# A change to a kernel

A Trainium2 kernel in raw Bass. Each change is traced through the code before it is run; then its result is given, and at the end why.

## The inputs

From the reference program:

~~~python
kernel_name = 'mk_xattn_seq_d2_seqx_r8_d2b663'
~~~

The reference program's inputs, by name, type and shape:

~~~text
x: float32 [32, 128, 128]
ctx_1024: float32 [32, 128, 128]
itok_BxS_0_255: int32 [32, 128]
mask_BxS2_if1: int32 [32, 128]
L0_xattn_Wq: float32 [128, 128]
L0_xattn_bq: float32 [128]
L0_xattn_Wk: float32 [128, 128]
L0_xattn_bk: float32 [128]
L0_xattn_Wv: float32 [128, 128]
L0_xattn_bv: float32 [128]
L0_xattn_Wo: float32 [128, 128]
L0_xattn_bo: float32 [128]
L0_xattn_ln_gamma: float32 [128]
L0_xattn_ln_beta: float32 [128]
L1_xattn_gamma_q: float32 [128]
L1_xattn_gamma_kv: float32 [128]
L1_xattn_Wq: float32 [128, 128]
L1_xattn_Wk: float32 [128, 128]
L1_xattn_Wv: float32 [128, 128]
L1_xattn_Wo: float32 [128, 128]
~~~

## The kernel

This version passes the check below. Parts that the changes do not touch are left out, as marked.

~~~python
from contextlib import ExitStack
import concourse.bass as bass
from concourse import mybir
ALU = mybir.AluOpType
ACT = mybir.ActivationFunctionType
AX = mybir.AxisListType
F32 = mybir.dt.float32
BF16 = mybir.dt.bfloat16
I32 = mybir.dt.int32
LN_EPS = 1e-5
RMS_EPS = 1.1920929e-07
DEN_EPS = 1e-6
MASKED = -1e9
GROUP = 4
UNROLL = 2 * GROUP
TERMS = 6
RUNS = ((0, 3), (3, 2), (5, 1))
class Step:
    def __init__(self, base, it=None):
        self.base, self.it = base, it
        self.s = base % GROUP
    def b(self, lag):
        return Count(self.base + lag, UNROLL, self.it)
    def g(self, lag):
        return Count(self.base // GROUP + lag, UNROLL // GROUP, self.it)
class Count:
    def __init__(self, first, stride, it):
        self.first, self.stride, self.it = first, stride, it
    def within(self, n):
        return 0 <= self.first < n
    def value(self, times=1, plus=0):
        v = self.first * times + plus
        if self.it is None:
            return max(v, 0)
        assert v > 0
        return v + self.it * (self.stride * times)
    def half(self):
        return Count(self.first // 2, self.stride // 2, self.it)
def xattn_kernel(nc, x, xT_in, ctx, cT_in, idx, mask, w_qk, w_rest, cols_in, rows_in, out):
    B, S, D = x.shape
    H = 16
    HD = D // H
    T = H // 2
    NG = B // GROUP
    GT = GROUP * S
    E_ROWS = TERMS * HD
    MASK_ROW = 2 * E_ROWS
    M_ROW = MASK_ROW + 1
    A_ROWS = MASK_ROW + 1
    B_ROWS = M_ROW + 2
    CH = 4
    SCALE = float(HD) ** -0.5
    FLOOR_SCALE = DEN_EPS * HD
    SETUP_OPS = 14
    P = 128
    assert S == P and D == P and NG >= 8 and NG % 2 == 0
    es = ExitStack()
    with es:
        def sb(name, shape, dt=F32):
            return es.enter_context(nc.sbuf_tensor(name, shape, dt))
        def sem(name):
            return es.enter_context(nc.semaphore(name))
        def sems(name, n):
            return [sem(f"{name}{i}") for i in range(n)]
        q_scr = [nc.dram_tensor(f"q_scr{i}", [TERMS, D, GT], BF16).ap() for i in range(2)]
        k_scr = [nc.dram_tensor(f"k_scr{i}", [TERMS, D, GT], BF16).ap() for i in range(2)]
        ident = sb("ident", [P, P])
        wqk = sb("wqk", [P, 2, P])
        wrest = sb("wrest", [P, 6, P])
        woT, wq1T, wo1T = wrest[:, 3, :], wrest[:, 4, :], wrest[:, 5, :]
        cols = sb("cols", [P, 5])
        rows_bc = sb("rows_bc", [P, 3, P])
        ones = sb("ones", [2, GT], BF16)
        bv_rep = sb("bv_rep", [P, P])
        c0 = sb("c0", [P, P])
        pos = sb("pos", [P, 3])
        m_half = sb("m_half", [P, GROUP])
        eps = sb("eps", [P, GROUP + 2])
        xT = [sb(f"xT{i}", [P, GT]) for i in range(2)]
        cTk = [sb(f"cTk{i}", [P, GT]) for i in range(2)]
        cTv = [sb(f"cTv{i}", [P, GT]) for i in range(2)]
        cg = [sb(f"cg{i}", [P, GROUP, P]) for i in range(2)]
        xres = [sb(f"xres{i}", [P, GROUP, P]) for i in range(2)]
        maskb = [sb(f"maskb{i}", [P, GT], I32) for i in range(2)]
        idxb = [sb(f"idxb{i}", [P, GT], I32) for i in range(2)]
        onehot = [sb(f"onehot{i}", [P, 3, GT]) for i in range(2)]
        keep = sb("keep", [P, GT])
        mrow = sb("mrow", [1, GT], BF16)
        q3 = sb("q3", [P, 3, GT], BF16)
        k3 = sb("k3", [P, 3, GT], BF16)
        rq = sb("rq", [P, GT])
        kf = sb("kf", [P, GT])
        rk = sb("rk", [P, GT])
        qst = [sb(f"qst{i}", [P, T, 2, GT], BF16) for i in range(2)]
        kst = [sb(f"kst{i}", [P, T, GT], BF16) for i in range(2)]
        cssq = [sb(f"cssq{i}", [P, GROUP]) for i in range(2)]
        cms = sb("cms", [P, GROUP])
# ... lines 98 to 138 left out
        def bank(name):
            return es.enter_context(nc.psum_tensor(name, [P, 512], F32))
# ... lines 141 to 145 left out
        ps_sel = bank("ps_sel")
        wqk_in, wrest_in, vec_in, ones_in = sem("wqk_in"), sem("wrest_in"), sem("vec_in"), sem("ones_in")
        rows_ok = sem("rows_ok")
        pool_setup, ones_ok, qst_zero, vpad_ok = sem("pool_setup"), sem("ones_ok"), sem("qst_zero"), sem("vpad_ok")
        wt_ok, bv_ok, c0_ps, c0_ok = sem("wt_ok"), sem("bv_ok"), sem("c0_ps"), sem("c0_ok")
        x_in, ck_in, cv_in, c_in, mask_in = [sems(n, 2) for n in ("x_in", "ck_in", "cv_in", "c_in", "mask_in")]
        idx_in, xres_in = sems("idx_in", 2), sems("xres_in", 2)
        q_ps, q_hi, q_r, q_mid, q_lo = [sem(n) for n in ("q_ps", "q_hi", "q_r", "q_mid", "q_lo")]
        k_ps, k_f, k_hi, k_r, k_mid, k_lo = [sem(n) for n in ("k_ps", "k_f", "k_hi", "k_r", "k_mid", "k_lo")]
        keep_ok, mrow_ok = sem("keep_ok"), sem("mrow_ok")
        q_written, k_written = sem("q_written"), sem("k_written")
        q_stacked, k_stacked = sems("q_stacked", 2), sems("k_stacked", 2)
        cssq_ok, cms_ok, crs_ok = sem("cssq_ok"), sem("cms_ok"), sem("crs_ok")
# ... lines 159 to 172 left out
        FIRST, LOOP, LAST = -2 * GROUP, UNROLL, B + GROUP
        LOOPS = (B - 2 * GROUP - LOOP) // UNROLL
        def run(eng, step):
            for n in range(FIRST, LOOP):
                step(Step(n))
            with eng.Fori(0, LOOPS) as it:
                for s in range(UNROLL):
                    step(Step(LOOP + s, it))
            for n in range(LOOP + LOOPS * UNROLL, LAST):
                step(Step(n))
        def rows_of(tensor, g):
            at = g.value(GROUP)
            part = tensor[at:at + GROUP] if g.it is None else tensor[bass.ds(at, GROUP)]
            return part.rearrange("b s d -> s b d")
        def columns_of(tensor, g):
            at = g.value(GT)
            return tensor[:, at:at + GT] if g.it is None else tensor[:, bass.ds(at, GT)]
        def bcast_of(tensor, g):
            at = g.value(GT)
            flat = tensor.rearrange("(a b) s -> a (b s)", a=1)
            part = flat[:, at:at + GT] if g.it is None else flat[:, bass.ds(at, GT)]
            return part.to_broadcast([P, GT])
        block = es.enter_context(nc.Block())
        @block.sync
        def _(sp):
            sp.dma_start(wqk[:, :, :], w_qk).then_inc(wqk_in, 16)
            def write_q(scr, i):
                t0, n = RUNS[i]
                sp.dma_start(scr[t0:t0 + n].rearrange("t r n -> r t n"),
                             q3[:, i:i + 1, :].to_broadcast([P, n, GT])).then_inc(q_written, 16)
            def write_k(scr, i):
                t0, n = RUNS[i]
                sp.dma_start(scr[t0:t0 + n].rearrange("t r n -> r t n"), k3[:, 0:n, :]).then_inc(k_written, 16)
            def read_q(p):
                for e in range(2):
                    sp.dma_start(qst[p][E_ROWS * e:E_ROWS * (e + 1), :, e, :],
                                 head_rows(q_scr[p], e)).then_inc(q_stacked[p], 16)
            def read_k(p):
                for e in range(2):
                    sp.dma_start(kst[p][E_ROWS * e:E_ROWS * (e + 1), :, :].rearrange("p t n -> p (t n)"),
                                 head_rows(k_scr[p], e)).then_inc(k_stacked[p], 16)
            def copy_mask_row(p):
                sp.dma_start(kst[p][MASK_ROW:MASK_ROW + 1, :, :],
                             mrow[0:1, None, :].to_broadcast([1, T, GT])).then_inc(k_stacked[p], 16)
            def load_idx(g, p):
                sp.dma_start(idxb[p][:, :], bcast_of(idx, g)).then_inc(idx_in[p], 16)
            def load_cTv(g, p):
                sp.dma_start(cTv[p][:, :], columns_of(cT_in, g)).then_inc(cv_in[p], 16)
            def head_rows(scr, e):
                return scr[:, HD * T * e:HD * T * (e + 1), :].rearrange("t (d a) n -> t d (a n)", a=T)
            def load_group(g, p):
                sp.dma_start(xT[p][:, :], columns_of(xT_in, g)).then_inc(x_in[p], 16)
                sp.dma_start(cTk[p][:, :], columns_of(cT_in, g)).then_inc(ck_in[p], 16)
                sp.dma_start(maskb[p][:, :], bcast_of(mask, g)).then_inc(mask_in[p], 16)
            def load_context(g, p):
                sp.dma_start(cg[p][:, :, :], rows_of(ctx, g)).then_inc(c_in[p], 16)
            def step(st):
                s = st.s
                if st.it is None and st.base == FIRST:
                    first, second = Count(0, 0, None), Count(1, 0, None)
                    load_group(first, 0)
                    sp.dma_start(wrest[:, :, :], w_rest).then_inc(wrest_in, 16)
                    load_context(first, 0)
                    sp.wait_ge(ones_ok, 1)
                    for i in range(2):
                        sp.dma_start(qst[i][MASK_ROW:MASK_ROW + 1, :, :, :].rearrange("p t e n -> p (t e) n"),
                                     ones[0:1, None, :].to_broadcast([1, 2 * T, GT])).then_inc(ones_in, 16)
                        sp.dma_start(kst[i][M_ROW:M_ROW + 2, :, :],
                                     ones[0:2, None, :].to_broadcast([2, T, GT])).then_inc(ones_in, 16)
                    sp.wait_ge(q_hi, 1)
                    write_q(q_scr[0], 0)
                    sp.wait_ge(q_mid, 1)
                    write_q(q_scr[0], 1)
                    sp.dma_start(xT[1][:, :], columns_of(xT_in, second)).then_inc(x_in[1], 16)
                    sp.wait_ge(q_lo, 1)
                    write_q(q_scr[0], 2)
                    sp.wait_ge(k_hi, 1)
                    write_k(k_scr[0], 2)
                    sp.wait_ge(q_written, 48)
                    sp.wait_ge(qst_zero, 2)
                    read_q(0)
                    sp.wait_ge(k_mid, 1)
                    write_k(k_scr[0], 1)
                    sp.wait_ge(k_lo, 1)
                    write_k(k_scr[0], 0)
                    sp.dma_start(cTk[1][:, :], columns_of(cT_in, second)).then_inc(ck_in[1], 16)
                    sp.wait_ge(k_written, 48)
                    read_k(0)
                    sp.wait_ge(mrow_ok, 1)
                    copy_mask_row(0)
                    sp.dma_start(maskb[1][:, :], bcast_of(mask, second)).then_inc(mask_in[1], 16)
                    sp.dma_start(rows_bc[:, :, :].rearrange("p a n -> p (a n)"),
                                 rows_in.rearrange("(b a) n -> b (a n)", b=1).to_broadcast([P, 3 * P])).then_inc(rows_ok, 16)
                    load_cTv(first, 0)
                    load_idx(first, 0)
                    load_context(second, 1)
                g = st.g(2)
                if s == 0 and g.first >= 2 and g.within(NG):
                    load_group(g, g.first % 2)
                b, g = st.b(1), st.g(1)
                if b.within(B):
                    qs = qst[(b.first // GROUP) % 2]
                    at = (b.first % GROUP) * S
                    for i, (m, ok) in enumerate(((m_hi, m_hi_ok), (m_lo, m_lo_ok))):
                        if i == 1 and s == 0 and g.within(NG):
                            sp.wait_ge(q_written, g.value(48, 48))
                        sp.wait_ge(ok, b.value(plus=1))
                        sp.dma_start(qs[M_ROW + i:M_ROW + i + 1, :, :, at:at + S].rearrange("p t e n -> p (t e) n"),
                                     m[:, :]).then_inc(m_stacked, 16)
                p, started = g.first % 2, g.first == 0
                if s == 0 and g.within(NG) and not started:
                    sp.wait_ge(k_lo, g.value(plus=1))
                    for i in range(3):
                        write_k(k_scr[p], i)
                    sp.wait_ge(b_ps, g.value(4 * GROUP, -4 * GROUP))
                    read_q(p)
                if s == 1 and g.within(NG) and not started:
                    sp.wait_ge(k_written, g.value(48, 48))
                    read_k(p)
                    sp.wait_ge(mrow_ok, g.value(plus=1))
                    copy_mask_row(p)
                    if g.first >= 2 or g.it is not None:
                        sp.wait_ge(vkv_ps, g.value(GROUP, -GROUP))
                    load_cTv(g, p)
                g = st.g(2)
                if s == 0 and g.first >= 2 and g.within(NG):
                    load_context(g, g.first % 2)
                p = g.first % 2
                started = g.first == 0
                if s == 1 and g.within(NG) and not started:
                    sp.wait_ge(q_lo, g.value(plus=1))
                    for i in range(3):
                        write_q(q_scr[p], i)
                if s == 3 and g.within(NG) and not started:
                    if g.first >= 2:
                        sp.wait_ge(onehot2_ok, g.value(plus=-1))
                        sp.wait_ge(onehot_ok, g.value(plus=-1))
                    load_idx(g, p)
                g = st.g(1)
                if s == 2 and g.within(NG):
                    sp.wait_ge(xb_ok, g.value(GROUP, -GROUP))
                    sp.dma_start(xres[g.first % 2][:, :, :], rows_of(x, g)).then_inc(xres_in[g.first % 2], 16)
# ... lines 315 to 322 left out
        def _(pool):
            setup = [0]
            def alone(ins):
                ins.then_inc(pool_setup, 1)
                setup[0] += 1
                pool.wait_ge(pool_setup, setup[0])
            pool.memset(ones[:, :], 1.0).then_inc(ones_ok, 1)
            pool.memset(qst[1][0:2 * E_ROWS, :, :, :].rearrange("p t e n -> p (t e n)").bitcast(F32), 0.0).then_inc(qst_zero, 1)
            alone(pool.memset(ident[:, :], 0.0))
            alone(pool.affine_select(out=ident[:, :], in_=ident[:, :], compare_op=ALU.not_equal, fill=1.0,
                                     base=0, pattern=[[-1, P]], channel_multiplier=1))
            alone(pool.iota(pos[:, :], pattern=[[-1, 3]], base=1, channel_multiplier=1,
                            allow_small_or_imprecise_dtypes=True))
            alone(pool.memset(eps[:, 0:GROUP], RMS_EPS))
# ... lines 337 to 345 left out
            pool.sem_inc(vpad_ok, 1)
            def power(dst, base, n, ok):
                return pool.tensor_tensor(dst, base, m_half[:, 0:n], ALU.pow).then_inc(ok, 1)
            def step(st):
                s = st.s
# ... lines 351 to 353 left out
                if b.within(B):
# ... lines 355 to 361 left out
                    pool.tensor_tensor(x1[b.first % 4][:, :], t2[:, :], rows_bc[:, 2, :], ALU.add).then_inc(x1_ok, 1)
                if s == 3 and hot and not st.b(-2).within(B):
                    pool.wait_ge(idx_in[hot_g.first % 2], hot_g.half().value(16, 16))
                if hot:
                    p, j = hot_g.first % 2, (0 if s == 3 else 1)
                    hot_j = pool.tensor_scalar(onehot[p][:, j, :], idxb[p][:, :], pos[:, j:j + 1], None, ALU.is_equal)
                    if j == 1:
                        hot_j.then_inc(onehot_ok, 1)
# ... lines 370 to 401 left out
                    pool.wait_ge(mv_ok, b.value(plus=1))
                    pool.tensor_tensor(ve[:, :], mv[:, 1:2], eps[:, GROUP + 1:GROUP + 2], ALU.add).then_inc(ve_ok, 1)
                    pool.wait_ge(nmr_ok, b.value())
                    pool.tensor_tensor(nmu[:, :], zero[:, :], mv[:, 0:1], ALU.subtract).then_inc(nmu_ok, 1)
                    pool.wait_ge(ve_ok, b.value(plus=1))
                    pool.wait_ge(t1_ok, b.value())
                    power(rstd[:, :], ve[:, :], 1, rstd_ok)
                    pool.wait_ge(nmu_ok, b.value(plus=1))
                    pool.wait_ge(rstd_ok, b.value(plus=1))
                    pool.tensor_tensor(nmr[:, :], nmu[:, :], rstd[:, :], ALU.mult).then_inc(nmr_ok, 1)
                g = st.g(2)
                if s == 2 and g.within(NG):
                    pool.wait_ge(k_hi, g.value(plus=1))
                    pool.wait_ge(k_mid, g.value())
                    pool.tensor_tensor(rk[:, :], kf[:, :], k3[:, 0, :], ALU.subtract).then_inc(k_r, 1)
                if s == 3 and g.within(NG):
                    pool.wait_ge(k_mid, g.value(plus=1))
                    pool.tensor_tensor(k3[:, 2, :], rk[:, :], k3[:, 1, :], ALU.subtract).then_inc(k_lo, 1)
                if s == 1 and g.within(NG):
                    pool.wait_ge(q_mid, g.value(plus=1))
                    pool.tensor_tensor(q3[:, 2, :], rq[:, :], q3[:, 1, :], ALU.subtract).then_inc(q_lo, 1)
            run(pool, step)
        @block.tensor
        def _(pe):
            pe.wait_ge(wqk_in, 16)
            def step(st):
                s = st.s
                cur, ahead, after = st.b(0), st.b(2), st.b(-1)
                def scores_kq(c):
                    if not cur.within(B):
                        return
                    p, at = (cur.first // GROUP) % 2, s * S
                    if c == 0:
                        pe.wait_ge(m_stacked, cur.value(32, 32))
                    pe.wait_ge(exp_ok, cur.value(4, c - 1))
                    for i in range(2):
                        t = 2 * c + i
                        last = nc.tensor.matmul(ps_b[c % 2][:, 2 * P * i:2 * P * (i + 1)],
                                                kst[p][0:B_ROWS, t, at:at + S],
                                                qst[p][0:B_ROWS, t, :, at:at + S], start=True, stop=True)
                    last.then_inc(b_ps, 1)
                def scores_qk(c):
                    if not ahead.within(B):
                        return
                    p, at = (ahead.first // GROUP) % 2, (ahead.first % GROUP) * S
                    if c == 0 and ahead.it is None and ahead.first == 0:
                        pe.wait_ge(ones_in, 16 * 4)
                        pe.wait_ge(pool_setup, SETUP_OPS)
                        pe.wait_ge(wt_ok, 1)
                    if c == 0 and at == 0:
                        gh = st.g(1).half()
                        pe.wait_ge(q_stacked[p], gh.value(32, 32))
                        pe.wait_ge(k_stacked[p], gh.value(48, 48))
                    if c == 0:
                        pe.wait_ge(m_hi_ok, ahead.value())
                        pe.wait_ge(m_lo_ok, ahead.value())
                    else:
                        pe.wait_ge(a_max, ahead.value(4, 0 if c == 1 else c - 1))
                    for h in range(4 * c, 4 * c + 4):
                        t, e = h // 2, h % 2
                        last = nc.tensor.matmul(ps_a[c % 2][:, (h % 4) * P:(h % 4 + 1) * P],
                                                qst[p][0:A_ROWS, t, e, at:at + S],
                                                kst[p][0:A_ROWS, t, at:at + S], start=True, stop=True)
                    last.then_inc(a_ps, 1)
                def max_rows():
                    if ahead.within(B):
                        pe.wait_ge(a_max, ahead.value(4, 4))
                        nc.tensor.matmul(ps_a[0][0:H, 0:P], negmax[:, :], ident[:, :], start=True, stop=True).then_inc(mT_ps, 1)
                def values():
                    if not cur.within(B):
                        return
                    pe.wait_ge(v_ok, cur.value(plus=1))
                    if cur.it is None and cur.first == 0:
                        pe.wait_ge(c0_ok, 1)
                    pe.wait_ge(y_ok, cur.value())
                    for half in range(2):
                        pe.wait_ge(exp_ok, cur.value(4, 2 * half + 2))
                        for e in range(2):
                            for j in range(4):
                                h = 8 * half + 2 * j + e
                                last = nc.tensor.matmul(ps_tok[32 * j:32 * j + 32, P * half:P * (half + 1)],
                                                        vpad[cur.first % 2][:, h, :],
                                                        probs[cur.first % 2][:, h // 4, (h % 4) * P:(h % 4 + 1) * P],
                                                        start=(e == 0), stop=(e == 1))
                    last.then_inc(pv_ps, 1)
                def to_tokens():
                    if after.within(B):
                        pe.wait_ge(pvs_ok, after.value(plus=1))
                        for half in range(2):
                            last = nc.tensor.transpose(ps_tok[:, P * half:P * (half + 1)], pvs[:, half, :], ident[:, :])
                        last.then_inc(tok_ps, 1)
                def to_features():
                    if after.within(B):
                        pe.wait_ge(on_ok, after.value(plus=1))
                        nc.tensor.transpose(ps_tok[:, 0:P], on[:, :], ident[:, :]).then_inc(onT_ps, 1)
                def out_proj0():
                    if after.within(B):
                        pe.wait_ge(onT_ok, after.value(plus=1))
                        nc.tensor.matmul(ps_tok[:, 0:P], onT[:, :], woT, start=True, stop=True).then_inc(wo_ps, 1)
                def l1_transpose():
                    b = st.b(-2)
                    if b.within(B):
                        pe.wait_ge(x1_ok, b.value(plus=1))
                        pe.wait_ge(out_ok, b.value(plus=-1))
                        nc.tensor.transpose(ps_l1[:, 0:P], x1[b.first % 4][:, :], ident[:, :]).then_inc(x1T_ps, 1)
                def l1_query():
                    b = st.b(-2)
                    if b.within(B):
                        pe.wait_ge(x1T_ok, b.value(plus=1))
                        nc.tensor.matmul(ps_l1[:, 0:P], x1T[:, :], wq1T, start=True, stop=True).then_inc(q1_ps, 1)
                def select(which, done):
                    b = st.b(-2 - which)
                    if not b.within(B):
                        return
                    i = b.first % GROUP
                    if which == 0:
                        if i == 0:
                            pe.wait_ge(onehot_ok, st.g(0).value(plus=1))
                            pe.wait_ge(onehot2_ok, st.g(0).value(plus=1))
                        pe.wait_ge(prodv_ok, b.value())
                        pe.wait_ge(kv1_ok, b.value(plus=1))
                    else:
                        pe.wait_ge(prodk_ok, b.value(plus=1))
                    for j in range(3):
                        last = nc.tensor.matmul(ps_sel[:, P * j:P * (j + 1)],
                                                onehot[(b.first // GROUP) % 2][:, j, i * S:(i + 1) * S],
                                                kv1[b.first % 4][:, P * which:P * (which + 1)], start=True, stop=True)
                    last.then_inc(done, 1)
                def l1_out_transpose():
                    b = st.b(-3)
                    if b.within(B):
                        pe.wait_ge(o1_ok, b.value(plus=1))
                        if st.b(-2).within(B):
                            pe.wait_ge(q1_ok, st.b(-2).value(plus=1))
                        else:
                            pe.wait_ge(out_ok, b.value())
                        nc.tensor.transpose(ps_l1[:, 0:P], o1[:, :], ident[:, :]).then_inc(o1T_ps, 1)
                def l1_out_proj():
                    b = st.b(-3)
                    if b.within(B):
                        pe.wait_ge(o1T_ok, b.value(plus=1))
                        nc.tensor.matmul(ps_l1[:, 0:P], o1T[:, :], wo1T, start=True, stop=True).then_inc(wo1_ps, 1)
                def project_ctx():
                    b = st.b(1)
                    if not b.within(B):
                        return
                    i, p = b.first % GROUP, (b.first // GROUP) % 2
                    gb = Step(st.base - 1, st.it).g(2)
                    if s == 1 and gb.within(NG):
                        pe.wait_ge(q_r, gb.value(plus=1))
                    elif s == 2 and gb.within(NG):
                        pe.wait_ge(k_f, gb.value(plus=1))
                    else:
                        pe.wait_ge(kv1_ok, b.value())
                    if i == 0:
                        gh = Count(b.first // GROUP, UNROLL // GROUP, b.it).half()
                        pe.wait_ge(cv_in[p], gh.value(16, 16))
                    nc.tensor.matmul(ps_prep[:, 0:3 * P], cTv[p][:, i * S:(i + 1) * S],
                                     wrest[:, 0:3, :], start=True, stop=True).then_inc(vkv_ps, 1)
                def group_piece():
                    g = st.g(2)
                    if s > 1 or not g.within(NG):
                        return
                    p = g.first % 2
                    if st.b(1).within(B):
                        pe.wait_ge(kv1_ok, st.b(1).value(plus=1))
                    early = st.it is None and st.base < 0
                    k_bank = ps_l1 if early else ps_prep
                    if s == 0:
                        pe.wait_ge(x_in[p], g.half().value(16, 16))
                        pe.wait_ge(q_r, g.value())
                        nc.tensor.matmul(ps_prep[:, :], wqk[:, 0, :], xT[p][:, :], start=True, stop=True).then_inc(q_ps, 1)
                    else:
                        pe.wait_ge(ck_in[p], g.half().value(16, 16))
                        pe.wait_ge(k_f, g.value())
                        nc.tensor.matmul(k_bank[:, :], wqk[:, 1, :], cTk[p][:, :], start=True, stop=True).then_inc(k_ps, 1)
                if st.it is None and st.base == -1:
                    pe.wait_ge(bv_ok, 1)
                    nc.tensor.matmul(ps_tok[:, 0:P], bv_rep[:, :], woT, start=True, stop=True).then_inc(c0_ps, 1)
                to_tokens()
                scores_kq(0)
                scores_qk(0)
                scores_kq(1)
                scores_qk(1)
                to_features()
                l1_transpose()
                select(1, selv_ps)
                scores_kq(2)
                out_proj0()
                l1_query()
                scores_qk(2)
                scores_kq(3)
                select(0, selk_ps)
                scores_qk(3)
                vkv_first = s < 2 or (st.it is None and st.base == -1)
                if vkv_first:
                    project_ctx()
                l1_out_transpose()
                values()
                l1_out_proj()
                max_rows()
                if not vkv_first:
                    project_ctx()
                group_piece()
            run(pe, step)
        @block.scalar
        def _(act):
            with nc.allow_non_contiguous_dma("five numbers a partition, once"):
                act.dma_start(cols[:, :], cols_in).then_inc(vec_in, 16)
            act.wait_ge(vec_in, 16)
            act.activation(bv_rep[:, :], cols[:, 2:3].to_broadcast([P, P]), ACT.Copy).then_inc(bv_ok, 1)
            def scale_weights():
                act.wait_ge(wrest_in, 16)
                kv = wrest[:, 1:3, :].rearrange("p a n -> p (a n)")
                act.activation(kv, kv, ACT.Copy, scale=cols[:, 4:5])
                act.activation(wq1T, wq1T, ACT.Copy, scale=cols[:, 3:4]).then_inc(wt_ok, 1)
            def step(st):
                s = st.s
                cur = st.b(0)
                g2 = st.g(2)
                def exps(c):
                    if cur.within(B):
                        act.wait_ge(b_ps, cur.value(4, c + 1))
                        if c == 0:
                            act.wait_ge(pv_ps, cur.value(plus=-1))
                        act.activation(probs[cur.first % 2][:, c, :], ps_b[c % 2][:, :], ACT.Exp, scale=SCALE).then_inc(exp_ok, 1)
                def context_rows():
                    b = st.b(1)
                    if b.within(B):
                        if b.it is None and b.first == 0:
                            act.wait_ge(vpad_ok, 1)
                        act.wait_ge(vkv_ps, b.value(plus=1))
                        act.wait_ge(pv_ps, b.value(plus=-1))
                        v = vpad[b.first % 2][:, :, :].rearrange("p (t e) c -> p t e c", e=2)
                        src = ps_prep[:, 0:P].rearrange("p (t e d) -> p t e d", e=2, d=HD)
                        act.activation(v[:, :, 0, 0:HD], src[:, :, 0, :], ACT.Copy)
                        act.activation(v[:, :, 1, HD:2 * HD], src[:, :, 1, :], ACT.Copy).then_inc(v_ok, 1)
                    b = st.b(1)
                    if b.within(B):
                        gb = Count(b.first // GROUP, UNROLL // GROUP, b.it)
                        act.wait_ge(crs_ok, gb.value(plus=1))
                        act.wait_ge(selv_ps, b.value(plus=-3))
                        act.activation(kv1[b.first % 4][:, :], ps_prep[:, P:3 * P], ACT.Copy,
                                       scale=crs[gb.first % 2][:, b.first % GROUP:b.first % GROUP + 1]).then_inc(kv1_ok, 1)
                if st.it is None and st.base == FIRST + 3:
                    scale_weights()
                exps(0)
                b = st.b(-1)
                if b.within(B):
                    act.wait_ge(onT_ps, b.value(plus=1))
                    act.wait_ge(wo_ps, b.value())
                    act.activation(onT[:, :], ps_tok[:, 0:P], ACT.Copy).then_inc(onT_ok, 1)
                exps(1)
                b = st.b(-2)
                if b.within(B):
                    act.wait_ge(x1T_ps, b.value(plus=1))
                    act.wait_ge(q1_ps, b.value())
                    act.activation(x1T[:, :], ps_l1[:, 0:P], ACT.Copy).then_inc(x1T_ok, 1)
                exps(2)
                if s == 3 and g2.within(NG):
                    act.wait_ge(k_r, g2.value(plus=1))
                    act.activation(k3[:, 1, :], rk[:, :], ACT.Copy).then_inc(k_mid, 1)
                b = st.b(-2)
                if b.within(B):
                    act.wait_ge(x1_ok, b.value(plus=1))
                    act.wait_ge(floor_ok, b.value())
                    act.wait_ge(xssq_ok, b.value())
                    act.activation(sq_x[:, :], x1[b.first % 4][:, :], ACT.Square, scale=(FLOOR_SCALE / D) ** 0.5, accum_out=xssq[:, :]).then_inc(xssq_ok, 1)
                b = st.b(-2)
                if b.within(B):
                    act.wait_ge(q1_ps, b.value(plus=1))
                    act.wait_ge(prodk_ok, b.value())
                    act.activation(q1[:, :], ps_l1[:, 0:P], ACT.Copy).then_inc(q1_ok, 1)
                if s == 1 and g2.within(NG):
                    act.wait_ge(q_r, g2.value(plus=1))
                    act.activation(q3[:, 1, :], rq[:, :], ACT.Copy).then_inc(q_mid, 1)
                exps(3)
                if s == 2 and g2.within(NG):
                    act.wait_ge(k_f, g2.value(plus=1))
                    act.wait_ge(k_written, g2.value(48))
                    act.activation(k3[:, 0, :], kf[:, :], ACT.Copy).then_inc(k_hi, 1)
                if s < 2:
                    context_rows()
                b = st.b(-3)
                if b.within(B):
                    act.wait_ge(o1T_ps, b.value(plus=1))
                    act.wait_ge(wo1_ps, b.value())
                    act.activation(o1T[:, :], ps_l1[:, 0:P], ACT.Copy).then_inc(o1T_ok, 1)
                if cur.within(B):
                    act.wait_ge(pv_ps, cur.value(plus=1))
                    act.wait_ge(tok_ps, cur.value())
                    act.activation(pvs[:, :, :].rearrange("p a n -> p (a n)"), ps_tok[:, 0:2 * P], ACT.Copy).then_inc(pvs_ok, 1)
                b = st.b(2)
# ... lines 695 to 707 left out
                if b.within(B):
                    gb = Count(b.first // GROUP, UNROLL // GROUP, b.it)
                    p, i = gb.first % 2, b.first % GROUP
                    if i == 0:
# ... lines 712 to 715 left out
                if s == 0 and g2.within(NG):
                    act.wait_ge(q_ps, g2.value(plus=1))
                    act.wait_ge(q_written, g2.value(48))
                    act.activation(q3[:, 0, :], ps_prep[:, :], ACT.Identity, bias=cols[:, 0:1]).then_inc(q_hi, 1)
            run(act, step)
        @block.vector
        def _(dve):
            nc.vector.memset(qst[0][0:2 * E_ROWS, :, :, :].rearrange("p t e n -> p (t e n)").bitcast(F32), 0.0).then_inc(qst_zero, 1)
            dve.wait_ge(vec_in, 16)
            def step(st):
                s = st.s
                ahead = st.b(2)
                g2 = st.g(2)
                if st.it is None and st.base == -1:
                    dve.wait_ge(c0_ps, 1)
                    dve.wait_ge(rows_ok, 16)
                    nc.vector.tensor_tensor(c0[:, :], ps_tok[:, 0:P], rows_bc[:, 0, :], ALU.add).then_inc(c0_ok, 1)
                def maxima(c):
                    if ahead.within(B):
                        dve.wait_ge(a_ps, ahead.value(4, c + 1))
                        if c == 0:
                            dve.wait_ge(mT_ps, ahead.value())
                        nc.vector.tensor_reduce(negmax[:, 4 * c:4 * c + 4], ps_a[c % 2][:, :].rearrange("p (h k) -> p h k", h=4),
                                                AX.X, ALU.max, negate=True).then_inc(a_max, 1)
                def max_low():
                    if ahead.within(B):
                        dve.wait_ge(m_hi_ok, ahead.value(plus=1))
                        dve.wait_ge(m_stacked, ahead.value(32))
                        nc.vector.tensor_tensor(m_lo[:, :], ps_a[0][0:H, 0:P], m_hi[:, :], ALU.subtract).then_inc(m_lo_ok, 1)
                a, b, c = st.b(-1), st.b(-2), st.b(-3)
                pair = ps_tok[:, 0:2 * P].rearrange("p (t c) -> p t c", c=32)
                early = st.it is None and st.base < 0
                def masked_k():
                    if s == 2 and g2.within(NG):
                        dve.wait_ge(k_ps, g2.value(plus=1))
                        dve.wait_ge(keep_ok, g2.value(plus=1))
                        dve.wait_ge(k_r, g2.value())
                        k_bank = ps_l1 if early else ps_prep
                        nc.vector.scalar_tensor_tensor(out=kf[:, :], in0=k_bank[:, :], scalar=cols[:, 1:2],
                                                       in1=keep[:, :], op0=ALU.add, op1=ALU.mult).then_inc(k_f, 1)
                def mask_row_and_onehot():
                    if s == 3 and g2.within(NG):
                        g1 = st.g(1)
                        if g1.first >= 0:
                            dve.wait_ge(k_stacked[g1.first % 2], g1.half().value(48, 48))
                        nc.vector.tensor_scalar(mrow[0:1, :], maskb[g2.first % 2][0:1, :], 0.0, MASKED / SCALE, ALU.is_equal, ALU.mult).then_inc(mrow_ok, 1)
                    g = st.g(1)
                    if s == 3 and g.within(NG):
# ... lines 764 to 766 left out
                        dve.wait_ge(selv_ps, g.value(GROUP, -GROUP))
                        nc.vector.tensor_scalar(onehot[g.first % 2][:, 2, :], idxb[g.first % 2][:, :], pos[:, 2:3], None, ALU.is_equal).then_inc(onehot2_ok, 1)
                if early:
                    masked_k()
                if a.within(B):
                    dve.wait_ge(tok_ps, a.value(plus=1))
                    nc.vector.reciprocal(rden[:, :, :], pair[:, :, 16:32:HD]).then_inc(rden_ok, 1)
                if a.within(B):
                    dve.wait_ge(rden_ok, a.value(plus=1))
                    dve.wait_ge(onT_ps, a.value())
                    nc.vector.tensor_tensor(on[:, :].rearrange("p (t e d) -> p t e d", e=2, d=HD),
                                            pair[:, :, 0:16].rearrange("p t (e d) -> p t e d", d=HD),
                                            rden[:, :, :, None].to_broadcast([P, T, 2, HD]), ALU.mult).then_inc(on_ok, 1)
                if c.within(B):
                    dve.wait_ge(den_ok, c.value(plus=1))
                    dve.wait_ge(floor_ok, c.value(plus=1))
                    nc.vector.tensor_scalar(denm[:, :], den[:, :], floor[:, :], None, ALU.max).then_inc(denm_ok, 1)
                maxima(0)
                if c.within(B):
# ... lines 786 to 788 left out
                if c.within(B):
                    dve.wait_ge(rec_ok, c.value(plus=1))
                    nc.vector.tensor_tensor(wn[:, :, :], w48[:, :, :], rec[:, None, :].to_broadcast([P, 3, H]), ALU.mult).then_inc(wn_ok, 1)
                if c.within(B):
                    dve.wait_ge(wn_ok, c.value(plus=1))
                    dve.wait_ge(selv_ps, c.value(plus=1))
                    dve.wait_ge(o1_ok, c.value())
                    nc.vector.tensor_tensor(prodv[:, :, :].rearrange("p j (h d) -> p (j h) d", d=HD),
                                            ps_sel[:, 0:3 * P].rearrange("p (c d) -> p c d", d=HD),
                                            wn[:, :, :].rearrange("p j h -> p (j h)")[:, :, None].to_broadcast([P, 3 * H, HD]),
                                            ALU.mult).then_inc(prodv_ok, 1)
                if s == 1 and g2.within(NG):
                    dve.wait_ge(q_hi, g2.value(plus=1))
                    dve.wait_ge(q_lo, g2.value())
                    nc.vector.scalar_tensor_tensor(out=rq[:, :], in0=ps_prep[:, :], scalar=cols[:, 0:1],
                                                   in1=q3[:, 0, :], op0=ALU.add, op1=ALU.subtract).then_inc(q_r, 1)
                if not early:
                    masked_k()
                if a.within(B):
# ... lines 808 to 815 left out
                if s == 1 and g2.within(NG):
                    dve.wait_ge(mask_in[g2.first % 2], g2.half().value(16, 16))
                    nc.vector.tensor_scalar(keep[:, :], maskb[g2.first % 2][:, :], 0.0, None, ALU.not_equal).then_inc(keep_ok, 1)
                if not early:
                    mask_row_and_onehot()
                if a.within(B):
                    dve.wait_ge(bn_ok, a.value(plus=1))
                    dve.wait_ge(nmu_ok, a.value())
                if b.within(B):
                    dve.wait_ge(selk_ps, b.value(plus=1))
                    dve.wait_ge(q1_ok, b.value(plus=1))
                    nc.vector.tensor_tensor(prodk[:, :, :].rearrange("p (j h) d -> p j (h d)", j=3),
                                            ps_sel[:, 0:3 * P].rearrange("p (j n) -> p j n", j=3),
                                            q1[:, None, :].to_broadcast([P, 3, P]), ALU.mult).then_inc(prodk_ok, 1)
                if a.within(B):
                    nc.vector.bn_aggr(mv[:, :], bn[:, :]).then_inc(mv_ok, 1)
# ... lines 832 to 841 left out
                if c.within(B):
                    gc = Count(c.first // GROUP, UNROLL // GROUP, c.it)
                    dve.wait_ge(wo1_ps, c.value(plus=1))
                    if c.first % GROUP == 0:
# ... lines 846 to 848 left out
                max_low()
                if early:
                    mask_row_and_onehot()
            run(dve, step)
_WEIGHTS = ('L0_xattn_Wv', 'L1_xattn_Wk', 'L1_xattn_Wv', 'L0_xattn_Wo', 'L1_xattn_Wq', 'L1_xattn_Wo')
_COLS = ('L0_xattn_bv', 'L1_xattn_gamma_q', 'L1_xattn_gamma_kv')
_ROWS = ('L0_xattn_bo', 'L0_xattn_ln_gamma', 'L0_xattn_ln_beta')
def kernel(**inputs):
# ... lines 857 to 863 left out
    def heads(w):
        return w.reshape(8, 2, D // 16, -1).transpose(1, 2, 0, 3).reshape(D, -1)
    laid_out = {
        "x": x,
        "xT": x.reshape(-1, D).T,
        "ctx": ctx,
        "ctxT": ctx.reshape(-1, D).T,
        "idx": a['itok_BxS_0_255'],
        "mask": a['mask_BxS2_if1'],
        "w_qk": _np.stack([heads(a['L0_xattn_Wq']).T, heads(a['L0_xattn_Wk']).T], axis=1),
        "w_rest": _np.stack([a[n].T for n in _WEIGHTS], axis=1),
        "cols": _np.concatenate([heads(a['L0_xattn_bq']), heads(a['L0_xattn_bk'])] + [a[n][:, None] for n in _COLS], axis=1),
        "rows": _np.stack([a[n] for n in _ROWS]),
    }
    nc = _bacc.Bacc("TRN2", target_bir_lowering=False, num_devices=1)
    arrays, args = {}, []
    for name, v in laid_out.items():
        v = _np.ascontiguousarray(v)
        arrays[f"in_{name}_dram"] = v
        args.append(nc.dram_tensor(f"in_{name}_dram", v.shape, _mybir.dt.from_np(v.dtype), kind="ExternalInput").ap())
    args.append(nc.dram_tensor("out_0_dram", shape, _mybir.dt.float32, kind="ExternalOutput").ap())
# ... lines 885 to 888 left out
~~~

## The check

Each version is built for the chip and then run in the instruction-level simulator with its race detector on. The run must end, and the outputs must be finite and agree with the reference within bounds. A version can fail by a data race, a semaphore race, a deadlock, NaN or inf, wrong values, a read of memory that it has not written, or a refusal by the build. The simulator fills memory that was never written with NaN and refuses most reads of bytes that still belong to an earlier tile.

## Change 1, to the kernel above

~~~diff
--- before.py
+++ after.py
@@ -231,39 +231,31 @@
                 if st.it is None and st.base == FIRST:
                     first, second = Count(0, 0, None), Count(1, 0, None)
                     load_group(first, 0)
-                    sp.dma_start(wrest[:, :, :], w_rest).then_inc(wrest_in, 16)
                     load_context(first, 0)
-                    sp.wait_ge(ones_ok, 1)
-                    for i in range(2):
-                        sp.dma_start(qst[i][MASK_ROW:MASK_ROW + 1, :, :, :].rearrange("p t e n -> p (t e) n"),
-                                     ones[0:1, None, :].to_broadcast([1, 2 * T, GT])).then_inc(ones_in, 16)
-                        sp.dma_start(kst[i][M_ROW:M_ROW + 2, :, :],
-                                     ones[0:2, None, :].to_broadcast([2, T, GT])).then_inc(ones_in, 16)
+                    load_group(second, 1)
                     sp.wait_ge(q_hi, 1)
                     write_q(q_scr[0], 0)
                     sp.wait_ge(q_mid, 1)
                     write_q(q_scr[0], 1)
-                    sp.dma_start(xT[1][:, :], columns_of(xT_in, second)).then_inc(x_in[1], 16)
                     sp.wait_ge(q_lo, 1)
                     write_q(q_scr[0], 2)
                     sp.wait_ge(k_hi, 1)
                     write_k(k_scr[0], 2)
-                    sp.wait_ge(q_written, 48)
-                    sp.wait_ge(qst_zero, 2)
-                    read_q(0)
+                    sp.dma_start(wrest[:, :, :], w_rest).then_inc(wrest_in, 16)
                     sp.wait_ge(k_mid, 1)
                     write_k(k_scr[0], 1)
                     sp.wait_ge(k_lo, 1)
                     write_k(k_scr[0], 0)
-                    sp.dma_start(cTk[1][:, :], columns_of(cT_in, second)).then_inc(ck_in[1], 16)
+                    sp.wait_ge(q_written, 48)
+                    sp.wait_ge(qst_zero, 2)
+                    read_q(0)
                     sp.wait_ge(k_written, 48)
                     read_k(0)
                     sp.wait_ge(mrow_ok, 1)
                     copy_mask_row(0)
-                    sp.dma_start(maskb[1][:, :], bcast_of(mask, second)).then_inc(mask_in[1], 16)
+                    load_cTv(first, 0)
                     sp.dma_start(rows_bc[:, :, :].rearrange("p a n -> p (a n)"),
                                  rows_in.rearrange("(b a) n -> b (a n)", b=1).to_broadcast([P, 3 * P])).then_inc(rows_ok, 16)
-                    load_cTv(first, 0)
                     load_idx(first, 0)
                     load_context(second, 1)
                 g = st.g(2)
@@ -575,9 +567,12 @@
                         pe.wait_ge(ck_in[p], g.half().value(16, 16))
                         pe.wait_ge(k_f, g.value())
                         nc.tensor.matmul(k_bank[:, :], wqk[:, 1, :], cTk[p][:, :], start=True, stop=True).then_inc(k_ps, 1)
-                if st.it is None and st.base == -1:
+                if st.it is None and st.base == -2:
                     pe.wait_ge(bv_ok, 1)
                     nc.tensor.matmul(ps_tok[:, 0:P], bv_rep[:, :], woT, start=True, stop=True).then_inc(c0_ps, 1)
+                early = st.it is None and st.base < 0
+                if early:
+                    project_ctx()
                 to_tokens()
                 scores_kq(0)
                 scores_qk(0)
@@ -593,14 +588,13 @@
                 scores_kq(3)
                 select(0, selk_ps)
                 scores_qk(3)
-                vkv_first = s < 2 or (st.it is None and st.base == -1)
-                if vkv_first:
+                if s < 2 and not early:
                     project_ctx()
                 l1_out_transpose()
                 values()
                 l1_out_proj()
                 max_rows()
-                if not vkv_first:
+                if s >= 2 and not early:
                     project_ctx()
                 group_piece()
             run(pe, step)
@@ -608,6 +602,12 @@
         def _(act):
             with nc.allow_non_contiguous_dma("five numbers a partition, once"):
                 act.dma_start(cols[:, :], cols_in).then_inc(vec_in, 16)
+            act.wait_ge(ones_ok, 1)
+            for i in range(2):
+                act.dma_start(qst[i][MASK_ROW:MASK_ROW + 1, :, :, :].rearrange("p t e n -> p (t e) n"),
+                              ones[0:1, None, :].to_broadcast([1, 2 * T, GT])).then_inc(ones_in, 16)
+                act.dma_start(kst[i][M_ROW:M_ROW + 2, :, :],
+                              ones[0:2, None, :].to_broadcast([2, T, GT])).then_inc(ones_in, 16)
             act.wait_ge(vec_in, 16)
             act.activation(bv_rep[:, :], cols[:, 2:3].to_broadcast([P, P]), ACT.Copy).then_inc(bv_ok, 1)
             def scale_weights():
~~~

### Trace

1. The diff, hunk by hunk.
 - SP prologue: the `wrest` load moves from second place to after `write_k(k_scr[0], 2)`. The `ones` copies leave SP. `load_group(second, 1)` replaces three separate loads of `xT[1]`, `cTk[1]` and `maskb[1]`. `read_q(0)` moves below the K writes, and `load_cTv(first, 0)` moves above `rows_bc`.
 - PE `c0` matmul: base -1 becomes base -2. It touches `ps_tok`, `bv_rep`, `woT` and `c0_ps`.
 - PE `project_ctx()`: it moves to the head of each early step. It touches `ps_prep`, `cTv[0]`, `wrest[:, 0:3, :]` and `vkv_ps`.
 - PE later calls: `vkv_first` is replaced by `s < 2 and not early` and `s >= 2 and not early`.
 - ACT prologue: it gains `wait_ge(ones_ok, 1)` and four DMAs on `ones_in`.

2. `load_group(second, 1)` raises `x_in[1]`, `ck_in[1]` and `mask_in[1]` by 16 each, as the three removed DMAs did. For g=1, `half()` gives first 0, so the consumers wait for `value(16, 16)` = 16. Slot 1 has no earlier user. Group 3 is the next load of slot 1, and its code is unchanged. No count moves.

3. Does moving `wrest` later deadlock ACT? `scale_weights()` runs at base FIRST+3 = -5 and waits `wrest_in` 16. SP issues `wrest` after waits on `q_hi` 1, `q_mid` 1, `q_lo` 1 and `k_hi` 1. ACT makes `q_hi` at base -8, `q_mid` at -7 and `k_hi` at -6, all before -5. Pool makes `q_lo` after `q_mid`. ACT's `k_mid` at -5 comes after `scale_weights()`, and SP asks for `k_mid` only after issuing `wrest`. There is no cycle.

4. The `ones` copies on ACT. The removed waits are SP's `ones_ok` 1, now on ACT. Pool's first instruction is the memset of `ones` carrying `ones_ok`, which depends on nothing. Each copy adds 16, four make 64, and PE waits `16 * 4`, the full total. Rows: HD = 128/16 = 8, E_ROWS = 48 and MASK_ROW = 96. The zero memsets cover rows 0 to 95 and the `qst` copy writes row 96. On `kst` the copy writes rows 97 and 98, while the mask-row DMA writes row 96. The bytes are disjoint. ACT is an HWDGE issuer for a plain copy, so the operands are legal.

5. `read_q(0)` keeps its waits `q_written` 48 and `qst_zero` 2. `q_stacked[0]` reaches 32 and PE waits 32. The three K writes still total 48 before `read_k(0)`. `q3` and `k3` are rewritten for group 1 only behind `q_written` 48 and `k_written` 48 on ACT, and those writes are issued in the prologue without depending on group 1. This closes.

6. `project_ctx()` at the head of early steps. `b = st.b(1)` is within B only at base -1, so bases -8 to -2 return at once. At -1, s = 3, i = 0 and p = 0, so the branch waits `kv1_ok` ≥ 0, which is empty, then `cv_in[0]` 16. Are the earlier readers of `ps_prep` finished? Group 1's Q matmul wrote it at -4. ACT reads it for `q_hi`, and DVE reads it for `q_r` at -3 after waiting `q_hi` 2. PE at -2 ran `max_rows()` with `a_max` ≥ 4, raised by DVE instructions issued after that `q_r`. The Trainium skill's PSUM page calls the VectorE queue strict FIFO, so the read is done. Early K uses `ps_l1`. The weights are covered too: PE waited `wt_ok` in `scores_qk(0)` at -2. This access is ordered.

7. Is project_ctx called exactly once per step? Early steps call it only at the head. In later steps, s 0 and 1 take the first site and s 2 and 3 the second. The loop values s=0..3 match the old split. `early` is assigned before use in `step`; `group_piece` has its own local. Closed.

8. The `c0` matmul now stands at base -2, ahead of everything else in that step:
 `pe.wait_ge(bv_ok, 1)` and `nc.tensor.matmul(ps_tok[:, 0:P], bv_rep[:, :], woT, ...)`.
 It reads `woT = wrest[:, 3, :]`. The writer is SP's `sp.dma_start(wrest[:, :, :], w_rest).then_inc(wrest_in, 16)`. Which PE wait covers that DMA? The candidate is `pe.wait_ge(wt_ok, 1)`, since ACT raises `wt_ok` after `act.wait_ge(wrest_in, 16)`. That wait sits in `scores_qk(0)` under `ahead.first == 0`, which is base -2, after `to_tokens()` and `scores_kq(0)`. In the old code the matmul stood at -1, one step after it. Now it stands before it.

9. Could another PE wait carry the order? PE waits up to this point are:
 - start: `wqk_in` 16;
 - -8: `x_in[0]` 16, `q_r` 0;
 - -7: `ck_in[0]` 16, `k_f` 0;
 - -4: `x_in[1]` 16, `q_r` 1;
 - -3: `ck_in[1]` 16, `k_f` 1;
 - -2: `bv_ok` 1.
 `q_r` 1 comes from DVE at -7 and `k_f` 1 from DVE at -6. `k_f` 1 needs `k_ps` 1, `keep_ok` 1 and `k_r` 0, and none depends on `wrest_in`. `bv_ok` comes from ACT's prologue, behind `ones_ok` and `vec_in`. ACT consumes `wrest_in` only at -5, and no PE wait reaches an ACT instruction that late. `x_in[1]` and `ck_in[1]` belong to DMAs issued before `wrest`, so they could not cover it.

10. Timing of the pair. `wrest` is issued only after SP sees `k_hi` 1, and ACT makes `k_hi` 1 after `k_f` 1. PE is released for group 1's K matmul by `k_f` 1 as well, and the `c0` matmul follows directly with `bv_ok` long met. The DMA skill gives about 2 µs fixed cost per transfer, so PE very likely reads `woT` before the bytes land. Nothing orders the DMA write of `wrest[:, 3, :]` with the PE read, so this holds whatever the timing. If the read comes first the memory is also unwritten.

11. Remaining places. `ps_tok` has no earlier user at -2, and DVE waits `c0_ps` 1 before reading it at -1, with `rows_ok` still supplied by SP. `values()` at base 0 waits `c0_ok` 1. In `mask_row_and_onehot` some lines are left out, but it is unchanged and the finding does not rest on it.

12. Ranking. The single fault is the unordered pair on `wrest[:, 3, :]`, present on every schedule. Its appearance as an unwritten read depends on timing and is the same fault seen from the value side. With the race detector on, the unordered access is the expected first report, with a read of unwritten bytes as the alternative. The forecast is a data race.

Verdict before the run: it fails with a data race (chance of passing: 4 in 100).

### Result

The version read memory that it had not written, or went out of bounds.

~~~text
RuntimeError: Attempt to read data for sbuf tensor wrest (id: 8) accessed memory that's uninitialized
~~~

## Trying a fix

Steps 8 to 10 found this fault: the uninitialized `wrest` (id 8) is `woT`, read by the `c0` matmul at base -2 before any PE wait covers `wrest_in`. PE needs `wt_ok` 1 there, which ACT raises behind `wrest_in` 16.

~~~diff
--- before.py
+++ after.py
@@ -570,4 +570,5 @@
                 if st.it is None and st.base == -2:
                     pe.wait_ge(bv_ok, 1)
+                    pe.wait_ge(wt_ok, 1)
                     nc.tensor.matmul(ps_tok[:, 0:P], bv_rep[:, :], woT, start=True, stop=True).then_inc(c0_ps, 1)
                 early = st.it is None and st.base < 0
~~~

ACT raises `wt_ok` at base -5 after `wrest_in` 16, so the matmul now follows the load. PE already waits for the same count later in step -2, and neither ACT at -5 nor SP's prologue before the `wrest` load needs PE's step -2, so no cycle arises. No count changes. The remaining risk is a second fault behind the first, chiefly `project_ctx()` at the head of step -1 and left-out lines. Chance of passing: 92 in 100.

The patched version passed the check.

The patched version passed in the simulator and was not run on a chip. The added `wt_ok` wait cures the fault: the matmul now follows the `wrest` load. It also orders the matmul after ACT's scaling of the other slices, which `woT` does not need. A wait on `wrest_in` 16 at the same line would be the narrower order. The old `wt_ok` wait in `scores_qk(0)` is now redundant. The hoist to base -2 stays.

## Why change 1 failed

The deciding rule comes from the code and the message: a read needs a wait or an explicit drain that covers its writer. Before the change, `c0` stood at -1, after the `wt_ok` wait at -2, and SP issued the load right after `load_group(first, 0)`.

A chip could give wrong values too: the Trainium skill's DMA page guarantees landed data only at the full completion count, so whatever bytes `wrest` held before the load could enter `c0`.

The trace in hindsight. Steps 8, 9 and 10 hold and decide the case. Step 12 chose the wrong report: "With the race detector on, the unordered access is the expected first report". That assumed that the detector speaks before the memory check, and nothing printed supports it.

Step 10 already had the better evidence: SP issues `wrest` only after `k_hi` 1, while PE is released by `k_f` 1. Nothing writes `wrest` before that DMA, so an early read meets never-written bytes before the later write can form a pair with it. "If the read comes first the memory is also unwritten" treated as a side case what the same step had called very likely.

To carry over. When a consumer is hoisted within a prologue, check that a wait covering each operand's load still stands ahead of it. If the load was also delayed and is the buffer's first writer, work out whether the read comes before it, because the report is then likely an unwritten read.
